# Column-split pipelining of the final feed-forward tile through TensorE, VectorE and ScalarE

A Trainium2 kernel in raw Bass, reviewed for correctness before it was run.

## The reference

~~~python
import numpy as np
import jax
import jax.numpy as jnp
def _softmax(x, axis=-1):
    return jax.nn.softmax(x, axis=axis)
def _gelu(x):
    return jax.nn.gelu(x, approximate=True)
def _silu(x):
    return jax.nn.silu(x)
def _sigmoid(x):
    return jax.nn.sigmoid(x)
def _layernorm(x, axis=-1, eps=1e-05):
    m = jnp.mean(x, axis=axis, keepdims=True)
    v = jnp.var(x, axis=axis, keepdims=True)
    return (x - m) / jnp.sqrt(v + eps)
def _scatter_add(tgt, idx, src, axis=0):
    return tgt.at[idx].add(src)
def _segment_sum(src, seg, n):
    return jax.ops.segment_sum(src, seg, n)
kernel_name = 'mk_recurrent_d1_jaxref_r2_0768df'
def setup_inputs(seed: int=0):
    np.random.seed(seed)
    _w = jnp.asarray
    def _L0_attn_setup():
        import jax, jax.numpy as jnp
        import numpy as np
        B, T, D, R = (8, 1024, 1024, 4)
        key = jax.random.key(seed)
        ks = jax.random.split(key, 9)
        u = jax.random.normal(ks[0], (B, T, D), dtype=jnp.float32)
        a = 3.0 + 0.2 * jax.random.uniform(ks[1], (D,), dtype=jnp.float32)
        b = 0.02 * jax.random.normal(ks[2], (D,), dtype=jnp.float32)
        c = 0.02 * jax.random.normal(ks[3], (D,), dtype=jnp.float32)
        d = 0.02 * jax.random.normal(ks[4], (D,), dtype=jnp.float32)
        gate_w = jax.random.normal(ks[5], (D, D), dtype=jnp.float32) / np.float32(np.sqrt(D))
        gate_b = jnp.zeros((D,), dtype=jnp.float32)
        d_lr_u = 0.02 * jax.random.normal(ks[6], (D, R), dtype=jnp.float32)
        d_lr_v = 0.02 * jax.random.normal(ks[7], (R, D), dtype=jnp.float32)
        return {'u': u, 'a': a, 'b': b, 'c': c, 'd': d, 'gate_w': gate_w, 'gate_b': gate_b, 'd_lr_u': d_lr_u, 'd_lr_v': d_lr_v}
    _L0_attn_in = _L0_attn_setup()
    def _L0_ffn_setup():
        import jax, jax.numpy as jnp
        import numpy as np
        TOP_K = 2
        key = jax.random.key(seed)
        ks = jax.random.split(key, 5)
        B, S, D, INTER, E = (4, 1024, 1024, 1024, 8)
        x = jax.random.normal(ks[0], (B, S, D), dtype=jnp.float32)
        w1 = jax.random.normal(ks[1], (INTER, D), dtype=jnp.float32) * (1.0 / np.sqrt(D))
        w3 = jax.random.normal(ks[2], (INTER, INTER), dtype=jnp.float32) * (1.0 / np.sqrt(INTER))
        w2 = jax.random.normal(ks[3], (D, INTER), dtype=jnp.float32) * (1.0 / np.sqrt(INTER))
        wr = jax.random.normal(ks[4], (E, D), dtype=jnp.float32) * (1.0 / np.sqrt(D))
        return {'x': x, 'w1': w1, 'w3': w3, 'w2': w2, 'wr': wr}
    _L0_ffn_in = _L0_ffn_setup()
    _d = {'L0_attn_u': _L0_attn_in['u'], 'L0_attn_a': _L0_attn_in['a'], 'L0_attn_b': _L0_attn_in['b'], 'L0_attn_c': _L0_attn_in['c'], 'L0_attn_d': _L0_attn_in['d'], 'L0_attn_gate_w': _L0_attn_in['gate_w'], 'L0_attn_gate_b': _L0_attn_in['gate_b'], 'L0_attn_d_lr_u': _L0_attn_in['d_lr_u'], 'L0_attn_d_lr_v': _L0_attn_in['d_lr_v'], 'L0_ffn_w1': _L0_ffn_in['w1'], 'L0_ffn_w3': _L0_ffn_in['w3'], 'L0_ffn_w2': _L0_ffn_in['w2'], 'L0_ffn_wr': _L0_ffn_in['wr']}
    _x0 = _d['L0_attn_u']
    _d['L0_attn_u'] = jax.random.normal(jax.random.fold_in(jax.random.key(seed), 1), (4, 1024, 1024), dtype=_x0.dtype)
    del _x0
    return _d
def reference(L0_attn_u, L0_attn_a, L0_attn_b, L0_attn_c, L0_attn_d, L0_attn_gate_w, L0_attn_gate_b, L0_attn_d_lr_u, L0_attn_d_lr_v, L0_ffn_w1, L0_ffn_w3, L0_ffn_w2, L0_ffn_wr):
    def _L0_attn_ref(u, a, b, c, d, gate_w, gate_b, d_lr_u, d_lr_v):
        import jax, jax.numpy as jnp
        import numpy as np
        B, T, D, R = (8, 1024, 1024, 4)
        Bs, Ts, Ds = u.shape
        rank = d_lr_u.shape[1]
        g = jax.nn.sigmoid(jnp.einsum('btd,ed->bte', u, gate_w) + gate_b)
        u_g = u * g
        aa = jnp.tanh(a)
        u_mean = jnp.mean(u_g, axis=1, keepdims=True)
        d_lr = u_mean @ d_lr_u @ d_lr_v / max(1.0, float(rank))
        d_eff = d + d_lr
        G = jnp.cumprod(jnp.broadcast_to(aa, (Ts, Ds)), axis=0)
        bu = b * u_g
        G_safe = G.at[0].set(jnp.maximum(G[0], 1e-06))
        z = bu / G_safe
        s = G * jnp.cumsum(z, axis=1)
        y = c * s + d_eff * u_g
        return y
    def _L0_ffn_ref(x, w1, w3, w2, wr):
        import jax, jax.numpy as jnp
        import numpy as np
        TOP_K = 2
        B, S, D = x.shape
        xr = x.reshape(-1, D)
        route_probs = jax.nn.softmax(xr @ wr.T, axis=-1)
        routes_k, indices_k = jax.lax.top_k(route_probs, TOP_K)
        gates = routes_k / jnp.sum(routes_k, axis=-1, keepdims=True)
        h = jax.nn.silu(xr @ w1.T)
        h = jax.nn.silu(h @ w3.T)
        h = h @ w2.T
        out = jnp.zeros_like(xr)
        for k in range(TOP_K):
            out = out.at[indices_k[:, k]].add(gates[:, k:k + 1] * h)
        return out.reshape(B, S, D)
    x = L0_attn_u
    xn = _layernorm(x, axis=-1)
    s = _L0_attn_ref(xn, L0_attn_a, L0_attn_b, L0_attn_c, L0_attn_d, L0_attn_gate_w, L0_attn_gate_b, L0_attn_d_lr_u, L0_attn_d_lr_v)
    g = _silu(_L0_ffn_ref(xn, L0_ffn_w1, L0_ffn_w3, L0_ffn_w2, L0_ffn_wr))
    x = x + s * g
    return x
_drawn_inputs = setup_inputs
def setup_inputs(seed=0):
    import zlib
    import numpy as np
    out = dict(_drawn_inputs(seed))
    spreads = {'L0_attn_gate_b': (0.0, 0.8)}
    factors = {'L0_attn_a': 8.0,
     'L0_attn_b': 8.0,
     'L0_attn_c': 8.0,
     'L0_attn_gate_w': 4.385,
     'L0_attn_d_lr_u': 8.0,
     'L0_attn_d_lr_v': 8.0,
     'L0_ffn_w1': 7.842,
     'L0_ffn_w3': 2.955,
     'L0_ffn_wr': 8.0}
    for name, (base, spread) in spreads.items():
        noise = np.random.default_rng([zlib.crc32(name.encode()), seed]).standard_normal(out[name].shape)
        drawn = base * np.exp(spread * noise) if base else spread * noise
        out[name] = jnp.asarray(drawn.astype(out[name].dtype))
    for name, factor in factors.items():
        out[name] = (out[name] * factor).astype(out[name].dtype)
    return out
~~~

## The kernel before

This version passed the check below.

Parts that the change does not touch are left out, as marked.

~~~python
from contextlib import ExitStack
import concourse.bass as bass
from concourse import mybir
P = 128
D = 1024
KT = D // P
TOK = 4096
SEQ = 1024
UT = 1024
HT = 512
E = 8
RANK = 4
EPS = 1e-5
Q = 32
NQ = P // Q
QC = D // NQ
NU = 4
GATE = 4
L2 = 5
NN = L2 + NU
BATCH = (1, 2, 0, 3)
RAW = 2
SOURCE = {L2: 2, L2 + 1: 3, L2 + 2: 0, L2 + 3: 1}
FOLDED = tuple(n for n in SOURCE if SOURCE[n] < RAW)
JOBS = [(u, r) for u in (2, 3, 0, 1) for r in range(KT)] + [("wr", 0)]
JOBS += [("w1", r) for r in range(KT)]
PLACES = 9
BANKS = 5
# ... lines 29 to 31 left out
ALU = mybir.AluOpType
ACT = mybir.ActivationFunctionType
AX = mybir.AxisListType
CA, CB, CC, CD, CG, CU, CV, CW, CN = 0, 8, 16, 24, 32, 40, 72, 104, 360
CHAINS = ((0, 1), (2,), (3, 4), (5, 6))
CHAINS0 = ((0, 1), (3,), (2,), (4,), (5, 6))
OUT_OF = {1: (0, 0), 4: (1, 0), 5: (1, 1), 6: (0, 1)}
AT_OF = {v: k for k, v in OUT_OF.items()}
BLK = {"a": (0, 0), "c": (1, 0), "b": (0, 1), "d": (1, 1)}
LO_PLACE = ("l0", "l1", "f", "b", "c", "a", "d")
X_FROM = ("a", "c", "f", "b", "c", "a", "d")
PLACE = (
# ... lines 44 to 62 left out
TAIL, TAIL_AFTER = 7, 59
# ... lines 64 to 89 left out
TILES = [(n, p, j) for n in range(NN) for p in range(7) for j in range(4)]
# ... lines 91 to 93 left out
HI = counts(*((0, i) for i in (2, 4, 5, 6)), *((n, i) for n in range(1, NN) for i in range(7)))
LO = HI
TS = counts(*((0, k) for k in (2, 4, 1)), *((n, k) for n in range(1, NN) for k in (1, 2, 4, 3)))
SS = counts(*((0, k) for k in (1, 2, 4)), *((w, k) for w in (1, 2) for k in (1, 3, 2, 4)))
WH = counts(*((0, p) for p in (4, 2, 5, 6)), *((1, p) for p in range(5)), (2, 0), (1, 5), (2, 1), (1, 6),
            *((2, p) for p in range(2, 7)))
WO = counts(*((0, p) for p in (2, 4, 5, 6)), *((w, p) for w in (1, 2) for p in range(7)))
LN = counts(*((n, b) for n in range(RAW, GATE) for b in "acbd"))
LQ = counts(*((n, b) for n in range(GATE) for b in "acbd"))
FOLD = counts(*((n, b) for n in FOLDED for b in "acbd"))
PH = counts(*((n, i) for n in range(L2, NN - 1) for i in (1, 4, 5, 6)), *((NN - 1, i) for i in (4, 5, 1, 6)))
GX = counts(*((i, j) for i in OUT_OF for j in range(4)))
MV = counts(*(2 * u + h for u in (2, 3, 0, 1) for h in range(2)))
BACK = (counts(*range(RAW, GATE)), counts(*range(RAW, GATE), *((n, h) for n in FOLDED for h in range(2))))
PIECES = {"a": 4, "c": 2}
PART = counts(*((b, k) for b in "ac" for k in range(PIECES[b])))
HALVES = (slice(0, 2), slice(2, 4))
def program(nc, x, xT, xa, wB, w11, w1, wr, w2T, small, out):
# ... lines 112 to 129 left out
    xh_d = nc.dram_tensor("xh_d", (2, 2, P, 4, HT), F32).ap()
    H_d = nc.dram_tensor("H_d", (NU, 2, 2, P, 4, HT), F32).ap()
    sw_d = nc.dram_tensor("sw_d", (E, 1), F32).ap()
    mv_d = nc.dram_tensor("mv_d", (2 * NU, 2, HT), F32).ap()
    with ExitStack() as ctx:
        def sb(name, shape, dt=F32):
            return ctx.enter_context(nc.sbuf_tensor(name, shape, dt))
        def ps(name, shape):
            return ctx.enter_context(nc.psum_tensor(name, shape, F32))
        def sem(name):
            return ctx.enter_context(nc.semaphore(name))
        def both(name):
            with nc.sbuf_tensor(name + "f", [P, 4, HT], F32) as f:
                pass
            return f, sb(name + "r", [P, 4, HT], F32R)
        with nc.sbuf_tensor("w2f", [P, KT, D], F32) as w2f:
            pass
        W = [(both(f"wh{p}"), both(f"wl{p}")) for p in range(7)]
        X = []
        for q in range(PLACES):
            if q == TAIL:
                with nc.sbuf_tensor("tail", [P, 4, HT], F32) as tail:
                    pass
            X.append(both(f"x{q}"))
        s1 = sb("s1", [P, 4, HT])
        u3 = sb("u3", [P, 4, HT])
        rows = sb("rows", [P, 2, D])
        bcs = [sb(f"bc{h}", [P, 2, HT]) for h in range(2)]
        cst = sb("cst", [P, CN])
        L = sb("L", [P, TOK // P, E])
# ... lines 160 to 196 left out
        Gt, Gi, pr = piece(st0, 128, KT, E), piece(st0, 192, KT, E), piece(st0, 256, KT, RANK)
        xt = rows[:, :, :].rearrange("p a n -> p (a n)").rearrange("p (t n) -> p t n", n=HT)
        wr32 = cst[:, CW:CW + KT * Q].rearrange("p (k e) -> p k e", e=Q)
        tb = tail[:, :, :].rearrange("p a n -> p (a n)")
# ... lines 201 to 203 left out
        yt = lg[:, 0:KT * Q].rearrange("p (k e) -> p k e", e=Q)
        main = [ps(f"main{i}", [P, HT]) for i in range(BANKS)]
        lgp = [ps(f"lgp{i}", [P, HT]) for i in range(2)]
        spare = ps("spare", [P, HT])
        acc = [lgp[1], spare]
        s_row = [sem(f"s_row{i}") for i in range(2)]
# ... lines 210 to 240 left out
        s_fs = sem("s_fs")
        s_mm = sem("s_mm")
        s_pa = sem("s_pa")
        s_p3 = sem("s_p3")
        s_pv = sem("s_pv")
        s_sl = sem("s_sl")
        s_su = [sem(f"s_su{j}") for j in range(4)]
        s_ss = [sem(f"s_ss{j}") for j in range(4)]
        s_sg = [sem(f"s_sg{j}") for j in range(4)]
        s_gx = sem("s_gx")
        s_xt = [sem(f"s_xt{j}") for j in range(4)]
        s_ph = sem("s_ph")
        s_lq = sem("s_lq")
        s_rt = sem("s_rt")
        s_dl = sem("s_dl")
        s_th = sem("s_th")
        s_ac = sem("s_ac")
        s_st2 = sem("s_st2")
        s_mv = sem("s_mv")
        s_mvs = sem("s_mvs")
        s_mvd = sem("s_mvd")
        s_bc = [sem(f"s_bc{h}") for h in range(2)]
        s_hb = sem("s_hb")
        s_um = sem("s_um")
        s_one = sem("s_one")
        s_at = sem("s_at")
        s_att = sem("s_att")
        s_y = sem("s_y")
        s_yt = sem("s_yt")
        s_ye = sem("s_ye")
        s_w2 = sem("s_w2")
        s_x8 = sem("s_x8")
        s_oz = sem("s_oz")
        s_ft = sem("s_ft")
        s_fm = sem("s_fm")
        s_fe = sem("s_fe")
        s_fin = sem("s_fin")
        s_cp = sem("s_cp")
        s_out = sem("s_out")
        rows8 = [slice(Q * q, Q * q + E) for q in range(NQ)]
        def job_buf(q):
            return rows[:, q % 2, :]
        def job_loaded(on, q):
            on.wait_ge(s_row[q % 2], 16 * (q // 2 + 1))
        def job_done(on, q):
            on.wait_ge(s_st2, q + 1)
        def part(v, b, k):
            m = 4 // PIECES[b]
            return v[:, k * m:(k + 1) * m, :]
        def xf(n, name):
            return X[PLACE[n][name][0]][0][:, :, :]
        def xr(n, name):
            return X[PLACE[n][name][0]][1][:, :, :]
        def in_group(v, q):
            return v.rearrange("p (j q i) -> p q j i", q=NQ, i=Q)[:, q, :, :]
        def done(g):
            return 4 * (g + 1)
        def vacated(on, n, name):
            was = PLACE[n][name][1]
            if was is None:
                return
            if was == "T4":
                on.wait_ge(s_t, TS[(0, 4)])
                on.wait_ge(s_hi, HI[(0, 2)])
                on.wait_ge(s_lo, LO[(0, 2)])
            elif was == "T1":
                on.wait_ge(s_t, TS[(0, 1)])
                on.wait_ge(s_lq, LQ[(0, "b")])
# ... lines 309 to 311 left out
            else:
                on.wait_ge(s_mm, done(was))
        def raw_in(on, n, b):
            if n == 0 and b in "ac":
# ... lines 316 to 336 left out
        def part_in(on, b, k):
            on.wait_ge(s_xo0, PART[(b, k)])
            on.wait_ge(s_wo0, PART[(b, k)])
        def mm(n, i, j):
            return 4 * rank(n, i) + j + 1
        def pv(n, i, j):
            return 20 * n + 4 * (i - 2) + j + 1
        def pa(n, i, j):
# ... lines 345 to 347 left out
        def c_buf(n, i, j):
# ... lines 349 to 352 left out
            if i == 6:
                return s1[:, j, :]
            return xf(n, "o")[:, j, :] if n < L2 else xt[:, j, :]
        def c_ready(on, n, i, j):
            if i == 1:
                on.wait_ge(s_pa, pa(n, i, j))
            elif n < RAW:
                on.wait_ge(s_pv, pv(n, i, j))
            else:
                on.wait_ge(s_sl, sl(n, i, j))
        def c_gone(on, n, i, j):
            if n < GATE:
                if i in (1, 5):
                    on.wait_ge(s_su[j], 32 * n + (16 if i == 1 else 32))
                elif i == 6:
                    on.wait_ge(s_ss[j], 16 * n + 16)
                else:
                    on.wait_ge(s_sg[j], 16 * n + 16)
            elif n == GATE:
                on.wait_ge(s_gx, GX[(i, j)])
            else:
                on.wait_ge(s_ph, PH[(n, i)])
        def bank_free(on, n, i, j):
            was = before_in_bank[(n, i, j)]
            if was is None:
                return
            if was[1] < 2:
                on.wait_ge(s_pa, pa(*was))
            elif was[:2] == (0, 3):
                on.wait_ge(s_p3, was[2] + 1)
            else:
                on.wait_ge(s_pv, pv(*was))
        job_at = {at: q for q, at in enumerate(
            [(0, *at) for at in ((3, 3), (4, 1), (4, 3), (5, 0), (5, 2), (6, 0), (6, 1), (6, 3))]
            + [(1, *at) for at in ((0, 1), (0, 3), (1, 2), (2, 1), (2, 3), (3, 2), (4, 1), (5, 1), (6, 0), (6, 2))]
            + [(2, *at) for at in ((0, 1), (0, 3), (1, 2), (2, 1), (2, 3), (3, 0), (3, 2), (4, 1), (5, 1), (6, 0), (6, 2))]
            + [(3, *at) for at in ((0, 1), (0, 3), (1, 1), (1, 3), (2, 2), (3, 0), (3, 2), (4, 1), (5, 0), (5, 2), (6, 0),
                                   (6, 2))])}
        turned_at = {(0, 6, 0): 4, (1, 1, 1): 5, (2, 1, 3): 6, (2, 5, 1): 7, (3, 1, 3): 0, (3, 2, 3): 1, (3, 3, 3): 2,
                     (3, 5, 1): 3}
        back_at = {(0, 6, 1): (2, 0), (1, 1, 2): (2, 1), (2, 2, 0): (3, 0), (2, 5, 2): (3, 1)}
        save_at = {(1, 4, 3): "a", (1, 5, 2): "c", (2, 0, 1): "b", (2, 1, 0): "d"}
        ending = [bank[(NN - 1, 6, j)] for j in range(4)]
        FB = [b for b in range(BANKS) if b not in ending][0]
        made8 = [main[FB][:, 0:P], lgp[0][:, 0:P]]
        fb_user = {}
        for t, b in bank.items():
            fb_user[b] = t
        block = ctx.enter_context(nc.Block())
        @block.sync
        def _(eng):
            on = Waits(eng)
            def row(q):
                if q >= 2:
                    job_done(on, q - 2)
                of, r = JOBS[q]
                if of == "wr":
                    src = wr
                elif of == "w1":
                    src = w1[r * P:(r + 1) * P, :]
                else:
                    r0 = BATCH[of] * SEQ + r * P
                    src = x[r0:r0 + P, :]
                eng.dma_start(job_buf(q)[0:E, :] if of == "wr" else job_buf(q), src).then_inc(s_row[q % 2], 16)
            def sums_out():
                job_done(on, JOBS.index(("wr", 0)))
                eng.dma_start(sw_d, wrs[0:E, :]).then_inc(s_sws, 16)
            def sums_back():
                on.wait_ge(s_sws, 16)
                eng.dma_start(sw[:, :], sw_d.rearrange("e o -> (o e)").partition_broadcast(P)).then_inc(s_swl, 16)
            def first_block(b, k):
                src = xa[k] if b == "a" else part(xT[BATCH[0], 1, 0], b, k)
                eng.dma_start(part(xf(0, b), b, k), src).then_inc(s_x0[b][k], 16)
            def first_weights(b, k):
                eng.dma_start(part(w_from(0, 1), b, k), part(wB[0, 0, 1], b, k)).then_inc(s_w0[b][k], 16)
            def weights(w, p, o, k):
                if w:
                    on.wait_ge(s_mm, done(7 * ((GATE, L2)[w - 1] - 1) + p))
                eng.dma_start(w_f(p, 1), wB[w, o - 1, k - 1]).then_inc(s_wl[p], 16)
            def load(n, b):
# ... lines 433 to 490 left out
            for t in range(4, len(TILES)):
# ... lines 492 to 499 left out
                if n in (GATE, L2) and at == (0, 0):
                    weights(n - 3, 6, 1, 2)
                if GATE <= n < NN - 1:
                    for r in range(8):
                        if at == (r * 6 // 8, r % 2 * 2):
# ... lines 505 to 553 left out
                if n == NN - 1:
# ... lines 555 to 558 left out
                    if at == (3, 1):
                        on.wait_ge(s_mm, done(7 * (NN - 1) + 1))
                        for r in range(2):
                            eng.dma_start(w2f[:, 4 * r:4 * r + 4, :],
# ... lines 563 to 576 left out
        def _(eng):
# ... lines 578 to 582 left out
            count = [3]
            def link(ins):
                count[0] += 1
                ins.then_inc(s_po, 1)
                on.wait_ge(s_po, count[0])
            def deviations(s):
                job_done(on, 4 * MV[s] - 1)
                eng.tensor_scalar(mvu[:, s, 0:4], acs[:, s, 0, :], 1.0 / D, None, ALU.mult)
                link(eng.tensor_scalar(mvu[:, s, 4:8], acs[:, s, 1, :], 1.0 / D, EPS, ALU.mult, ALU.add))
                eng.tensor_tensor(mvu[:, s, 4:8], mvu[:, s, 4:8], mhalf[:, :], ALU.pow).then_inc(s_mv, 1)
            for s in MV:
# ... lines 594 to 596 left out
            eng.memset(y[:, :, E:Q], 0.0).then_inc(s_y, 1)
            on.wait_ge(s_mm, done(TAIL_AFTER))
            eng.memset(tb[:, 0:D + QC], 0.0).then_inc(s_oz, 1)
        @block.scalar
        def _(eng):
            on = Waits(eng)
            count = [0]
            def link(ins):
                count[0] += 1
                ins.then_inc(s_ac, 1)
                on.wait_ge(s_ac, count[0])
            on.wait_ge(s_po, 1)
            eng.activation(nm[:, :], mhalf[:, 0:1], ACT.Silu)
            for k in range(PIECES["a"]):
                eng.dma_start(part(w_from(0, 0), "a", k), w11[k]).then_inc(s_w0["a"][k], 16)
# ... lines 612 to 628 left out
            def first_weights(b, k):
                p = "ac".index(b)
                on.wait_ge(s_w0[b][k], 16)
                if (b, k) == ("a", 0):
                    eng.activation(w_r(0, 0)[:, 0, 2 * P:HT], w_from(0, 0)[:, 0, 2 * P:HT], ACT.Copy).then_inc(s_wh0, 1)
                    return
                eng.activation(part(w_r(p, 0), b, k), part(w_from(0, p), b, k), ACT.Copy).then_inc(s_wh0, 1)
# ... lines 636 to 644 left out
            def activated(n, b):
                on.wait_ge(s_fd, FOLD[(n, b)])
                eng.activation(xf(n, b), xf(n, b), ACT.Silu, scale=-1.0).then_inc(s_fs, 1)
            def high(n, i):
                vacated(on, n, f"h{i}")
# ... lines 650 to 656 left out
                    on.wait_ge(s_wl[p], wloads[(w, p)])
                else:
                    on.wait_ge(s_s, SS[(w, {5: 1, 2: 2, 3: 3, 6: 4}[p])])
                if (w, p) == (0, 6):
                    on.wait_ge(s_wo, WO[(0, 2)])
                eng.activation(w_r(p, 0), w_from(w, p), ACT.Copy).then_inc(s_wh, 1)
            def evict(n, i, j):
                bk = main[bank[(n, i, j)]][:, :]
                if i == 0:
                    on.wait_ge(s_mm, mm(n, i, j))
                    if n:
                        c_gone(on, n - 1, 6, j)
                    eng.activation(s1[:, j, :], bk, ACT.Copy).then_inc(s_pa, 1)
                elif (n, i) == (0, 3):
                    on.wait_ge(s_mm, mm(n, i, j))
                    c_gone(on, 0, 1, j)
                    eng.activation(u3[:, j, :], bk, ACT.Copy).then_inc(s_p3, 1)
                elif i == 1:
                    on.wait_ge(s_mm, mm(n, i, j))
                    if n >= L2:
                        vacated(on, n, "p")
                    elif n:
                        c_gone(on, n - 1, 5, j)
                    if n == GATE:
                        on.wait_ge(s_hb, 1)
                        eng.activation(c_buf(n, i, j), bk, ACT.Tanh, bias=hb[:, j:j + 1], scale=0.5).then_inc(s_pa, 1)
                    elif n < RAW:
                        eng.activation(c_buf(n, i, j), bk, ACT.Copy).then_inc(s_pa, 1)
                    else:
                        eng.activation(c_buf(n, i, j), bk, ACT.Silu).then_inc(s_pa, 1)
                elif i in OUT_OF and n >= RAW:
                    on.wait_ge(s_pv, pv(n, i, j))
                    c, o = c_buf(n, i, j), OUT_OF[i][0]
                    if n == GATE:
                        on.wait_ge(s_hb, 1)
                        eng.activation(c, c, ACT.Tanh, bias=hb[:, 4 * o + j:4 * o + j + 1], scale=0.5).then_inc(s_sl, 1)
                    else:
                        eng.activation(c, c, ACT.Silu).then_inc(s_sl, 1)
            def store(n, i, j):
                if n < GATE and i in OUT_OF:
                    c_ready(on, n, i, j)
                    o, h = OUT_OF[i]
                    eng.dma_start(H_d[n, o, h, :, j, :], c_buf(n, i, j)).then_inc(
                        s_ss[j] if i == 6 else s_sg[j] if i == 4 else s_su[j], 16)
            for k in range(PIECES["a"]):
                if k:
                    first_block("a", k)
                first_weights("a", k)
            first_block("c", 0)
            first_weights("c", 0)
            first_block("c", 1)
            for j in range(4):
                evict(0, 0, j)
            first_weights("c", 1)
            for e in range(2):
                weights3(e)
            for e in range(2):
                high3(e)
            for t in range(4, len(TILES)):
                n, p, j = TILES[t]
                at, m = (p, j), n + 1
# ... lines 718 to 768 left out
                if m in FOLDED:
# ... lines 770 to 772 left out
                    if at == (5, 2):
                        activated(m, "c")
                elif m < NN:
                    if at == (5, 0):
                        high(m, 0)
# ... lines 778 to 793 left out
                if (n, p, j) in job_at:
                    row_sums(job_at[(n, p, j)])
            evict(NN - 1, 6, 3)
            for e in range(2):
                on.wait_ge(s_fm, e + 1)
                eng.activation(gate8[:, e * P:(e + 1) * P], made8[e], ACT.Silu).then_inc(s_fe, 1)
            on.wait_ge(s_fin, 2)
            q = NQ - 1
            eng.dma_start(out[0:E, q * QC:(q + 1) * QC], fin[rows8[q], :]).then_inc(s_out, 16)
        @block.tensor
        def _(eng):
            on = Waits(eng)
            def three(o, sh, sl_, mh, ml, first, last):
                eng.matmul(o, sh, mh, start=first, stop=False, skip_group_check=True)
                eng.matmul(o, sh, ml, start=False, stop=False, skip_group_check=True)
                return eng.matmul(o, sl_, mh, start=False, stop=last, skip_group_check=True)
            def warm(idle, times):
                on.wait_ge(s_one, 1)
                for q in range(times):
                    eng.matmul(idle[:, q % 4 * P:(q % 4 + 1) * P], ones, ones, start=True, stop=True)
            def first_product(k):
                xh, xl = xr(0, "h0"), xr(0, "l0")
                wh, wl = w_r(0, 0), w_r(0, 1)
                out_of = [main[bank[(0, 0, j)]][:, :] for j in range(4)]
                js = [slice(j * P, (j + 1) * P) for j in range(4)]
                if k == 3:
                    part_in(on, "a", k)
                    for j in range(4):
                        three(out_of[j], wh[:, k, js[j]], wl[:, k, js[j]], xh[:, k, :], xl[:, k, :], False,
                              False).then_inc(s_mm, 1)
                    return
                if k == 0:
# ... lines 826 to 828 left out
                for j in range(4):
                    if k == 0 and j < 2:
                        on.wait_ge(s_wc, j + 1)
                    else:
                        on.wait_ge(s_wh0, PART[("a", k)])
                    eng.matmul(out_of[j], wh[:, k, js[j]], xh[:, k, :], start=(k == 0), stop=False, skip_group_check=True)
                on.wait_ge(s_xo0, PART[("a", k)])
                for j in range(4):
                    eng.matmul(out_of[j], wh[:, k, js[j]], xl[:, k, :], start=False, stop=False, skip_group_check=True)
                on.wait_ge(s_wo0, PART[("a", k)])
                for j in range(4):
                    eng.matmul(out_of[j], wl[:, k, js[j]], xh[:, k, :], start=False, stop=False, skip_group_check=True)
            def second_product(k):
                xh, xl = xr(0, "h1"), xr(0, "l1")
                wh, wl = w_r(1, 0), w_r(1, 1)
                part_in(on, "c", k * PIECES["c"] // 4)
                for j in range(4):
                    bank_free(on, 0, 1, j)
                    js = slice(j * P, (j + 1) * P)
                    ins = three(main[bank[(0, 1, j)]][:, :], wh[:, k, js], wl[:, k, js], xh[:, k, :], xl[:, k, :],
                                False, k == 3)
                    if k == 3:
                        ins.then_inc(s_mm, 1)
            def product(n, i, j):
                w = layer_of(n)
                o = main[bank[(n, i, j)]][:, :]
                bank_free(on, n, i, j)
                if (n, i) != (0, 3):
                    w_in(on, w, i)
                    x_in(on, n, i)
                xh, xl = xr(n, f"h{i}"), xr(n, lo_place(n, i))
                wh, wl = w_r(i, 0), w_r(i, 1)
                js = slice(j * P, (j + 1) * P)
                begins, ends = (i in [c[e] for c in chains(n)] for e in (0, -1))
                for k in range(4):
                    if (n, i) == (0, 3):
                        on.wait_ge(s_wz, k // 2 + 1)
                        on.wait_ge(s_lz, k // 2 + 1)
                    first, last = begins and k == 0, ends and k == 3
                    if n < L2:
                        ins = three(o, wh[:, k, js], wl[:, k, js], xh[:, k, :], xl[:, k, :], first, last)
                    else:
                        ins = three(o, xh[:, k, js], xl[:, k, js], wh[:, k, :], wl[:, k, :], first, last)
                ins.then_inc(s_mm, 1)
            def logits(n, b):
                kh, h = BLK[b]
                on.wait_ge(s_cst, 16)
                raw_in(on, n, b)
                if n and kh == 0:
                    on.wait_ge(s_rt, 2 * n + h - 1)
                for k in range(4):
                    for q in range(NQ):
                        ins = eng.matmul(lgp[h][Q * q:Q * (q + 1), 0:P].rearrange("p (j i) -> p j i", i=Q),
                                         wr32[:, 4 * kh + k, :], in_group(xf(n, b)[:, k, :], q),
                                         start=(kh == 0 and k == 0), stop=(kh == 1 and k == 3))
                ins.then_inc(s_lq, 1)
            def aggregate(n, i, of):
                o, h = OUT_OF[i]
                on.wait_ge(s_pz, 2)
                on.wait_ge(s_rt, 2 * NU)
                u = SOURCE[n]
                for j in of:
                    c_ready(on, n, i, j)
                    for q in range(NQ):
                        ins = eng.matmul(acc[o][Q * q:Q * (q + 1), 0:P].rearrange("p (k i) -> p k i", i=Q),
                                         Pz[:, 8 * u + 4 * h + j, :], in_group(c_buf(n, i, j), q),
                                         start=(n == L2 and h == 0 and j == 0), stop=(n == NN - 1 and h == 1 and j == 3))
                return ins
            def last_product(o, e):
                on.wait_ge(s_w2, 32)
                on.wait_ge(s_ft, 2 - o)
                on.wait_ge(s_pv, pv(*fb_user[FB]))
                on.wait_ge(s_yt, 1)
                for k in range(4 * o, 4 * o + 4):
                    for q in range(NQ):
                        r = q * QC + P * e
                        ins = eng.matmul(made8[e][Q * q:Q * (q + 1), :], tb[:, Q * k:Q * (k + 1)], w2f[:, k, r:r + P],
                                         start=(k == 4), stop=(k == 3))
                return ins
            warm(spare, 8)
            for k in range(4):
# ... lines 910 to 932 left out
            for i in (4, 5, 1, 6):
                aggregate(NN - 1, i, range(4)).then_inc(s_ph, 1)
            for e in range(2):
                last_product(1, e)
# ... lines 937 to 939 left out
        def _(eng):
            on = Waits(eng)
            count = [0]
            def link(ins):
                count[0] += 1
                ins.then_inc(s_dv, 1)
                on.wait_ge(s_dv, count[0])
            def tt(o, a, b, op):
# ... lines 948 to 997 left out
            def fold(n, b):
# ... lines 999 to 1002 left out
                job_done(on, len(JOBS) - 1)
                mean, rstd = bcs[1][:, 0, :], bcs[1][:, 1, :].unsqueeze(1).to_broadcast([P, 4, HT])
                for j in range(4):
                    o = 4 * kh + j
                    ins = eng.scalar_tensor_tensor(v[:, j, :], mean, ws[:, o:o + 1], v[:, j, :], ALU.mult, ALU.subtract)
                link(ins)
                tt(v, v, rstd, ALU.mult).then_inc(s_fd, 1)
            def low(n, i):
# ... lines 1011 to 1026 left out
            def x_sum(n, k):
# ... lines 1028 to 1030 left out
                if (n, k) == (0, 2):
                    raw_in(on, 0, "a")
                    on.wait_ge(s_hq, 2)
                    on.wait_ge(s_lz, 2)
                    tt(f, f, a, ALU.add).then_inc(s_t, 1)
                elif k == 1:
                    raw_in(on, n, "a")
# ... lines 1038 to 1082 left out
            def w_sum(w, k):
                def lo_of(p):
                    return w_f(p, 1)
                if k == 1:
                    if w == 0:
                        on.wait_ge(s_sd, 2)
                        on.wait_ge(s_wl[4], wloads[(0, 4)])
                        tt(lo_of(5), lo_of(5), lo_of(4), ALU.add).then_inc(s_s, 1)
                    else:
                        for p in (3, 4):
                            on.wait_ge(s_wl[p], wloads[(w, p)])
                        on.wait_ge(s_mm, done(7 * ((GATE, L2)[w - 1] - 1) + 5))
                        tt(lo_of(5), lo_of(3), lo_of(4), ALU.add).then_inc(s_s, 1)
                elif k == 3:
                    on.wait_ge(s_wl[2], wloads[(w, 2)])
                    on.wait_ge(s_s, SS[(w, 1)])
                    tt(lo_of(3), lo_of(2), lo_of(3), ALU.subtract).then_inc(s_s, 1)
                elif k == 2:
                    on.wait_ge(s_s, SS[(w, 1)])
                    if w:
                        on.wait_ge(s_s, SS[(w, 3)])
                    tt(w_from(w, 2), lo_of(5), lo_of(2), ALU.subtract).then_inc(s_s, 1)
                else:
                    on.wait_ge(s_s, SS[(w, 2)])
                    if w == 0:
                        on.wait_ge(s_wo0, PART[("c", 1)])
                    else:
                        on.wait_ge(s_wl[6], wloads[(w, 6)])
                    tt(lo_of(6), lo_of(6), w_from(w, 2), ALU.subtract).then_inc(s_s, 1)
            def low_weights(w, p):
                on.wait_ge(s_wh, WH[(w, p)])
                if p == 2:
                    on.wait_ge(s_s, SS[(w, 4 if w else 2)])
                elif p == 5:
                    on.wait_ge(s_s, SS[(w, 2)])
                elif p == 4:
                    on.wait_ge(s_s, SS[(w, 1)])
                tt(w_r(p, 1), w_from(w, p), w_r(p, 0).bitcast(F32), ALU.subtract).then_inc(s_wo, 1)
            def evict(n, i, j):
                if i < 2 or (n, i) == (0, 3):
                    return
                bk = main[bank[(n, i, j)]][:, :]
                on.wait_ge(s_mm, mm(n, i, j))
                old = s1[:, j, :]
                dst = old
                if i == 2:
                    on.wait_ge(s_pa, pa(n, 0, j))
                elif i == 3:
                    on.wait_ge(s_pv, pv(n, 2, j))
                    if n < L2:
                        c_gone(on, n, 1, j)
                    else:
                        c_gone(on, n - 1, 5, j)
                    dst = u3[:, j, :]
                elif i == 4:
                    if n < L2:
                        vacated(on, n, "o")
                    elif n == L2:
                        on.wait_ge(s_gx, 16)
                    else:
                        c_gone(on, n - 1, 4, j)
                    dst = c_buf(n, 4, j)
                    if n == 0:
                        on.wait_ge(s_pv, pv(0, 3, j))
                        old = u3[:, j, :]
                elif i == 5:
                    old = u3[:, j, :]
                    dst = old
                    on.wait_ge(s_pv, pv(n, 3, j))
                tt(dst, old, bk, ALU.add).then_inc(s_pv, 1)
            def upper(j):
                on.wait_ge(s_p3, j + 1)
                on.wait_ge(s_pv, pv(0, 2, j))
                tt(u3[:, j, :], u3[:, j, :], s1[:, j, :], ALU.add).then_inc(s_pv, 1)
            def gated(i, j):
                k = GX[(i, j)] - 1
# ... lines 1159 to 1163 left out
                first8 = (u3 if i == 1 else xf(GATE, "o"))[:, :, 0:E]
                ins = eng.scalar_tensor_tensor(buf, buf, 1.0, xt[:, k % 4, :], ALU.add, ALU.mult,
                                               accum_out=us[:, h, e:e + 1])
                if h == 0 and j == 3:
                    link(ins)
                    ins = eng.tensor_scalar(ug8[:, 4 * o:4 * o + 4, :], first8, 0.5, None, ALU.mult)
                ins.then_inc(s_gx, 1)
            def logits_turned(c):
                on.wait_ge(s_lq, 2 * (c + 1))
# ... lines 1173 to 1189 left out
            def two_greatest():
# ... lines 1191 to 1194 left out
                for r in range(2):
# ... lines 1196 to 1200 left out
                    if r == 0:
                        link(eng.scalar_tensor_tensor(rest, chosen[0], -3.0e38, of, ALU.mult, ALU.add))
                        of = rest
                tt(dl, top[:, 0, :], top[:, 1, :], ALU.subtract).then_inc(s_dl, 1)
            def shares():
                on.wait_ge(s_th, 1)
                on.wait_ge(s_pz, 1)
                eng.tensor_scalar(g12[:, 0, :], th, 0.5, 0.5, ALU.mult, ALU.add)
                link(eng.tensor_scalar(g12[:, 1, :], th, -0.5, 0.5, ALU.mult, ALU.add))
                tt(chosen[0], chosen[0], each(g12[:, 0, :]), ALU.mult)
                link(tt(chosen[1], chosen[1], each(g12[:, 1, :]), ALU.mult))
                tt(Pz[:, :, 0:E], chosen[0], chosen[1], ALU.add).then_inc(s_pz, 1)
            def mean_of_gated():
                on.wait_ge(s_cst, 16)
                on.wait_ge(s_gx, 16)
                link(tt(um[:, :], us[:, 0, :], us[:, 1, :], ALU.add))
                link(eng.tensor_scalar(um[:, :], um[:, :], 0.5 / SEQ, None, ALU.mult))
                du = cst[:, CU:CU + KT * RANK].rearrange("p (k r) -> p k r", r=RANK)
                link(tt(pr[:, :, :], du, um[:, :].unsqueeze(2).to_broadcast([P, KT, RANK]), ALU.mult))
                eng.tensor_reduce(prs[:, :], pr[:, :, :].rearrange("p k r -> p r k"), AX.X, ALU.add).then_inc(s_um, 1)
            def attention():
                on.wait_ge(s_at, 1)
                link(eng.tensor_copy(rr[:, :], lgp[0][:, 0:RANK]))
                dv = cst[:, CV:CV + KT * RANK].rearrange("p (k r) -> p k r", r=RANK)
                link(tt(pr[:, :, :], dv, rr[:, :].unsqueeze(1).to_broadcast([P, KT, RANK]), ALU.mult))
                link(eng.tensor_reduce(de[:, :], pr[:, :, :], AX.X, ALU.add))
                link(eng.scalar_tensor_tensor(de[:, :], de[:, :], 1.0 / max(1.0, float(RANK)), cst[:, CD:CD + KT],
                                              ALU.mult, ALU.add))
                on.wait_ge(s_hb, 2)
                link(eng.tensor_copy(Gt[:, :, 0], aa[:, :]))
# ... lines 1231 to 1240 left out
                for t in range(1, E):
                    link(tt(y[:, :, t], y[:, :, t], y[:, :, t - 1], ALU.add))
                link(tt(y8s, y8s, Gt[:, :, :], ALU.mult))
                link(tt(y8s, y8s, col(CC), ALU.mult))
                link(tt(ug8[:, :, :], ug8[:, :, :], de[:, :].unsqueeze(2).to_broadcast([P, KT, E]), ALU.mult))
                link(tt(y8s, y8s, ug8[:, :, :], ALU.add))
                on.wait_ge(s_y, 1)
                eng.transpose(yt[:, :, :].rearrange("p k e -> p (k e)"), y[:, :, :].rearrange("p k e -> p (k e)")).then_inc(s_yt, 1)
            def aggregate_turned(o):
                on.wait_ge(s_ph, PH[(NN - 1, 5 if o else 6)])
                on.wait_ge(s_oz, 1)
                eng.transpose(o32[o], acc[o][:, 0:P]).then_inc(s_ft, 1)
# ... lines 1253 to 1409 left out
            for e in range(2):
                of = slice(e * P, (e + 1) * P)
                on.wait_ge(s_fe, e + 1)
                link(tt(fin[:, of], gate8[:, of], y8[:, of], ALU.mult))
                tt(fin[:, of], fin[:, of], x8[:, of], ALU.add).then_inc(s_fin, 1)
def kernel(**inputs):
    import numpy as np
# ... lines 1417 to 1438 left out
    args = [nc.dram_tensor(n, a.shape, mybir.dt.from_np(a.dtype), kind="ExternalInput").ap() for n, a in arrays.items()]
    out = nc.dram_tensor("out", (TOK, D), F32, kind="ExternalOutput").ap()
# ... lines 1441 to 1444 left out
~~~

## The change

The last product tile of the last unit, `(NN - 1, 6, 3)`, sits on the critical path before the final aggregation. The change cuts its 512 output columns into two halves, `COLS[0]` and `COLS[1]`. The first half can then be added into `s1` and passed through Silu while TensorE still computes the second half. Two new semaphores, `s_half` and `s_halfv`, hand the first half from TensorE to VectorE and from VectorE to ScalarE, and the existing counts `s_mm`, `s_pv` and `s_sl` still mark the whole tile.

~~~diff
--- before.py
+++ after.py
@@ -274,8 +274,10 @@
         s_ft = sem("s_ft")
         s_fm = sem("s_fm")
         s_fe = sem("s_fe")
         s_fin = sem("s_fin")
+        s_half = sem("s_half")
+        s_halfv = sem("s_halfv")
         s_cp = sem("s_cp")
         s_out = sem("s_out")
         rows8 = [slice(Q * q, Q * q + E) for q in range(NQ)]
         def job_buf(q):
@@ -391,8 +393,10 @@
         turned_at = {(0, 6, 0): 4, (1, 1, 1): 5, (2, 1, 3): 6, (2, 5, 1): 7, (3, 1, 3): 0, (3, 2, 3): 1, (3, 3, 3): 2,
                      (3, 5, 1): 3}
         back_at = {(0, 6, 1): (2, 0), (1, 1, 2): (2, 1), (2, 2, 0): (3, 0), (2, 5, 2): (3, 1)}
         save_at = {(1, 4, 3): "a", (1, 5, 2): "c", (2, 0, 1): "b", (2, 1, 0): "d"}
+        LAST = (NN - 1, 6, 3)
+        COLS = [slice(e * HT // 2, (e + 1) * HT // 2) for e in range(2)]
         ending = [bank[(NN - 1, 6, j)] for j in range(4)]
         FB = [b for b in range(BANKS) if b not in ending][0]
         made8 = [main[FB][:, 0:P], lgp[0][:, 0:P]]
         fb_user = {}
@@ -683,8 +687,13 @@
                     elif n < RAW:
                         eng.activation(c_buf(n, i, j), bk, ACT.Copy).then_inc(s_pa, 1)
                     else:
                         eng.activation(c_buf(n, i, j), bk, ACT.Silu).then_inc(s_pa, 1)
+                elif (n, i, j) == LAST:
+                    on.wait_ge(s_halfv, 1)
+                    eng.activation(s1[:, j, COLS[0]], s1[:, j, COLS[0]], ACT.Silu)
+                    on.wait_ge(s_pv, pv(n, i, j))
+                    eng.activation(s1[:, j, COLS[1]], s1[:, j, COLS[1]], ACT.Silu).then_inc(s_sl, 1)
                 elif i in OUT_OF and n >= RAW:
                     on.wait_ge(s_pv, pv(n, i, j))
                     c, o = c_buf(n, i, j), OUT_OF[i][0]
                     if n == GATE:
@@ -859,8 +868,15 @@
                 xh, xl = xr(n, f"h{i}"), xr(n, lo_place(n, i))
                 wh, wl = w_r(i, 0), w_r(i, 1)
                 js = slice(j * P, (j + 1) * P)
                 begins, ends = (i in [c[e] for c in chains(n)] for e in (0, -1))
+                if (n, i, j) == LAST:
+                    for e in range(2):
+                        for k in range(4):
+                            ins = three(o[:, COLS[e]], xh[:, k, js], xl[:, k, js], wh[:, k, COLS[e]], wl[:, k, COLS[e]],
+                                        False, k == 3)
+                        ins.then_inc(s_mm if e else s_half, 1)
+                    return
                 for k in range(4):
                     if (n, i) == (0, 3):
                         on.wait_ge(s_wz, k // 2 + 1)
                         on.wait_ge(s_lz, k // 2 + 1)
@@ -1121,8 +1137,14 @@
             def evict(n, i, j):
                 if i < 2 or (n, i) == (0, 3):
                     return
                 bk = main[bank[(n, i, j)]][:, :]
+                if (n, i, j) == LAST:
+                    on.wait_ge(s_half, 1)
+                    tt(s1[:, j, COLS[0]], s1[:, j, COLS[0]], bk[:, COLS[0]], ALU.add).then_inc(s_halfv, 1)
+                    on.wait_ge(s_mm, mm(n, i, j))
+                    tt(s1[:, j, COLS[1]], s1[:, j, COLS[1]], bk[:, COLS[1]], ALU.add).then_inc(s_pv, 1)
+                    return
                 on.wait_ge(s_mm, mm(n, i, j))
                 old = s1[:, j, :]
                 dst = old
                 if i == 2:
~~~

## The check

The check is the build for the chip, then a run in the instruction-level simulator with its race detector on. The run must end, and the outputs must be finite and agree with the reference within bounds. The ways it can end:

A. it passes
B. a data race: two accesses to the same memory (SBUF, PSUM or DRAM) that nothing orders, a PSUM bank conflict among them
C. a semaphore race: a wait that different increments can meet, or an increment or clear that is not ordered with a wait and can change what the wait sees
D. deadlock or hang: instructions wait on each other for ever, whether the build finds the cycle, the simulator stops, or the run times out
E. NaN or inf turns up in an output or on the way
F. wrong values: finite, but they differ from the reference by more than the check allows
G. a read of memory that was never written or still holds another tile's data, or an access out of bounds
H. the build refuses the kernel: no space, an operand or instruction that the hardware rules do not allow, or a check of the builder such as low-precision accumulation
I. the chip stops the program with an error

## The review, before the run

**Riskiest place: the PSUM bank of the last tile.** `main` is allocated as `ps(f"main{i}", [P, HT])` with `HT = 512` in fp32. That is 2 KiB per partition, exactly one bank, so both halves of `o` lie in the same bank on all 128 partitions.

The new TensorE code issues 12 matmuls into `o[:, COLS[0]]`, and the last of them increments `s_half`. It then goes straight on with 12 matmuls into `o[:, COLS[1]]`, with no wait between the two.

VectorE does `on.wait_ge(s_half, 1)` and then `tt(s1[:, j, COLS[0]], s1[:, j, COLS[0]], bk[:, COLS[0]], ALU.add)`. Its read of bytes 0–1023 of the bank is therefore released just as TensorE starts writing bytes 1024–2047. The 12 remaining matmuls are ordered neither before nor after that read. The overlap is the purpose of the change, so it will occur.

The addresses are disjoint but the bank and quadrants are not. The Trainium skill's page "PSUM — Partial Sum Buffer" says that two engines on one bank and quadrant at once collide even on disjoint columns. It adds that the hardware does not arbitrate, and that semaphores must guard by bank and quadrant, not by address.

The visible parts of the earlier code keep this discipline:
- Where TensorE continues a chain in a bank that has just been read, as in products 0→1 and 5→6, `bank_free` makes it wait for `s_pa` or `s_pv`.
- `made8` puts its two halves in different banks, `main[FB]` and `lgp[0]`, so one can be read while the other is written.
- `logits` waits on `s_rt` before it writes `lgp[h]` again.

The new split is the only visible place where a reader and TensorE share a bank with nothing between them.

**The second half.** VectorE waits for `mm(n, i, j)`, which follows the last matmul. TensorE has then finished with the bank, so this read is safe.

**Semaphore counts.**
- `s_half` and `s_halfv` each get one increment and one wait at 1.
- `s_mm` still gets one increment for the tile (`s_mm if e else s_half`), `s_pv` one and `s_sl` one. Hence `mm`, `pv` and `sl` keep their values, and `aggregate` still sees the whole tile through `c_ready`.
- The first Silu has no increment, but the second follows it in ScalarE's order and carries `s_sl`. The old code relies on the same pattern in `shares` and `deviations`.

**Deadlock.** The waits form the chain TensorE → VectorE → ScalarE, and the new TensorE branch never waits on either consumer. No cycle is added.

**SBUF order on `s1`.**
- Before the first half, TensorE has passed `bank_free` for `(n, 6, j)`, the wait for product 5's eviction. That eviction waited for `pv(n, 3, j)`, which waited for `pv(n, 2, j)`. The old contents of `s1` are therefore complete when `s_half` fires.
- VectorE's second add writes `COLS[1]` while ScalarE works in place on `COLS[0]`. These are disjoint SBUF columns, where no bank rule applies.

**Accumulation.** Tile 6 ends the chain `(5, 6)`, so `begins` is false and `first` was already false for every `k`. Passing `False` keeps the bits set by product 5, and each half accumulates onto its own columns. `stop` at `k == 3` in each half is covered by `skip_group_check=True`.

**Shapes and operands.** `COLS` is 0:256 and 256:512. For `n >= L2` the stationary operand is `xh`/`xl` and the moving one is `wh`/`wl`. The new call matches that and slices moving and output columns alike. `w_in`, `x_in` and `bank_free` still run before the branch.

**Numerics.** Each output column gets the same products in the same `k` order. Silu is elementwise, so splitting it changes nothing.

**Build.** Two more semaphores and a few more instructions are added, with no new SBUF or PSUM space. A refusal is unlikely.

The place that deserves the least trust is VectorE's `COLS[0]` read, gated only by `s_half`. The remaining doubt is whether the race detector judges PSUM by bank or by byte.

Chances: A 14%, B 79%, C 1%, D 1%, E 0.5%, F 1.5%, G 1%, H 1%, I 1%.

Forecast: B

## The result

The version failed with a data race.

~~~text
PsumBankConflict: PSUM bank conflict (core 0): DVE READ(main2) and the earlier PE WRITE(main2) both use PSUM bank 2, partitions 0-31, and nothing orders them: the earlier instruction is PE instruction #3493 and engine DVE is only synchronized with PE instructions through #3481. Two engines may not access one 2048-byte PSUM bank within the same 32-partition quadrant at the same time, reads included and whether or not their bytes overlap (here partitions 0-127 on PE and 0-127 on DVE): the bank is one single-ported RAM per partition and the hardware does not arbitrate. On trn2 the NEFF runs to completion and NRT reports TRAINIUM_NC_ERROR_TYPE_PSUM_COLLISION (NRT_EXEC_COMPLETED_WITH_ERR, code 1004), a colliding read can return corrupted data and a colliding Activation or DVE write is mostly dropped; measured for every pairing of a PE write, an Activation read or write and a DVE read or write in one block, clean across quadrants and across banks. Order the two with a semaphore wait, or put them on different banks. (neuron-cc's scheduler fences such pairs, in a pass concourse does not run; Tile serializes the accesses to each PSUM bank.)
Prior Instruction I-5295 :  PE Matmult out=[dt.float32@main2_set+256:[[512, 128], [1, 256]]] in=[dt.float32r@wh6r_set+1792:[[2048, 128], [1, 256]], dt.float32r@x0r_set+1920:[[2048, 128], [1, 128]]] start_tensor_calc=False stop_tensor_calc=True tile_size=(128, 128) tile_position=(0, 0)  update:S[s_mm]++1
Current Instruction I-6642 : DVE TensorTensor wait:S[s_half]>=1 out=[dt.float32@s1_set+1536:[[2048, 128], [1, 256]]] in=[dt.float32@s1_set+1536:[[2048, 128], [1, 256]], dt.float32@main2_set:[[512, 128], [1, 256]]] op=AluOpType.add  update:S[s_halfv]++1
~~~

## The repair

A later version passed the same check. Against the failing version:

~~~diff
--- before.py
+++ after.py
@@ -269,20 +269,18 @@
         s_yt = sem("s_yt")
         s_ye = sem("s_ye")
         s_w2 = sem("s_w2")
         s_x8 = sem("s_x8")
         s_oz = sem("s_oz")
         s_ft = sem("s_ft")
         s_fm = sem("s_fm")
         s_fe = sem("s_fe")
         s_fin = sem("s_fin")
-        s_half = sem("s_half")
-        s_halfv = sem("s_halfv")
         s_cp = sem("s_cp")
         s_out = sem("s_out")
         rows8 = [slice(Q * q, Q * q + E) for q in range(NQ)]
         def job_buf(q):
             return rows[:, q % 2, :]
         def job_loaded(on, q):
             on.wait_ge(s_row[q % 2], 16 * (q // 2 + 1))
         def job_done(on, q):
             on.wait_ge(s_st2, q + 1)
@@ -388,20 +386,18 @@
             [(0, *at) for at in ((3, 3), (4, 1), (4, 3), (5, 0), (5, 2), (6, 0), (6, 1), (6, 3))]
             + [(1, *at) for at in ((0, 1), (0, 3), (1, 2), (2, 1), (2, 3), (3, 2), (4, 1), (5, 1), (6, 0), (6, 2))]
             + [(2, *at) for at in ((0, 1), (0, 3), (1, 2), (2, 1), (2, 3), (3, 0), (3, 2), (4, 1), (5, 1), (6, 0), (6, 2))]
             + [(3, *at) for at in ((0, 1), (0, 3), (1, 1), (1, 3), (2, 2), (3, 0), (3, 2), (4, 1), (5, 0), (5, 2), (6, 0),
                                    (6, 2))])}
         turned_at = {(0, 6, 0): 4, (1, 1, 1): 5, (2, 1, 3): 6, (2, 5, 1): 7, (3, 1, 3): 0, (3, 2, 3): 1, (3, 3, 3): 2,
                      (3, 5, 1): 3}
         back_at = {(0, 6, 1): (2, 0), (1, 1, 2): (2, 1), (2, 2, 0): (3, 0), (2, 5, 2): (3, 1)}
         save_at = {(1, 4, 3): "a", (1, 5, 2): "c", (2, 0, 1): "b", (2, 1, 0): "d"}
-        LAST = (NN - 1, 6, 3)
-        COLS = [slice(e * HT // 2, (e + 1) * HT // 2) for e in range(2)]
         ending = [bank[(NN - 1, 6, j)] for j in range(4)]
         FB = [b for b in range(BANKS) if b not in ending][0]
         made8 = [main[FB][:, 0:P], lgp[0][:, 0:P]]
         fb_user = {}
         for t, b in bank.items():
             fb_user[b] = t
         block = ctx.enter_context(nc.Block())
         @block.sync
         def _(eng):
@@ -682,23 +678,18 @@
                     elif n:
                         c_gone(on, n - 1, 5, j)
                     if n == GATE:
                         on.wait_ge(s_hb, 1)
                         eng.activation(c_buf(n, i, j), bk, ACT.Tanh, bias=hb[:, j:j + 1], scale=0.5).then_inc(s_pa, 1)
                     elif n < RAW:
                         eng.activation(c_buf(n, i, j), bk, ACT.Copy).then_inc(s_pa, 1)
                     else:
                         eng.activation(c_buf(n, i, j), bk, ACT.Silu).then_inc(s_pa, 1)
-                elif (n, i, j) == LAST:
-                    on.wait_ge(s_halfv, 1)
-                    eng.activation(s1[:, j, COLS[0]], s1[:, j, COLS[0]], ACT.Silu)
-                    on.wait_ge(s_pv, pv(n, i, j))
-                    eng.activation(s1[:, j, COLS[1]], s1[:, j, COLS[1]], ACT.Silu).then_inc(s_sl, 1)
                 elif i in OUT_OF and n >= RAW:
                     on.wait_ge(s_pv, pv(n, i, j))
                     c, o = c_buf(n, i, j), OUT_OF[i][0]
                     if n == GATE:
                         on.wait_ge(s_hb, 1)
                         eng.activation(c, c, ACT.Tanh, bias=hb[:, 4 * o + j:4 * o + j + 1], scale=0.5).then_inc(s_sl, 1)
                     else:
                         eng.activation(c, c, ACT.Silu).then_inc(s_sl, 1)
             def store(n, i, j):
@@ -863,24 +854,23 @@
                 o = main[bank[(n, i, j)]][:, :]
                 bank_free(on, n, i, j)
                 if (n, i) != (0, 3):
                     w_in(on, w, i)
                     x_in(on, n, i)
                 xh, xl = xr(n, f"h{i}"), xr(n, lo_place(n, i))
                 wh, wl = w_r(i, 0), w_r(i, 1)
                 js = slice(j * P, (j + 1) * P)
                 begins, ends = (i in [c[e] for c in chains(n)] for e in (0, -1))
-                if (n, i, j) == LAST:
-                    for e in range(2):
-                        for k in range(4):
-                            ins = three(o[:, COLS[e]], xh[:, k, js], xl[:, k, js], wh[:, k, COLS[e]], wl[:, k, COLS[e]],
-                                        False, k == 3)
-                        ins.then_inc(s_mm if e else s_half, 1)
+                if (n, i) == (NN - 1, 6):
+                    for k in range(4):
+                        for of in (slice(0, HT // 2), slice(HT // 2, HT)):
+                            ins = three(o[:, of], xh[:, k, js], xl[:, k, js], wh[:, k, of], wl[:, k, of], False, k == 3)
+                    ins.then_inc(s_mm, 1)
                     return
                 for k in range(4):
                     if (n, i) == (0, 3):
                         on.wait_ge(s_wz, k // 2 + 1)
                         on.wait_ge(s_lz, k // 2 + 1)
                     first, last = begins and k == 0, ends and k == 3
                     if n < L2:
                         ins = three(o, wh[:, k, js], wl[:, k, js], xh[:, k, :], xl[:, k, :], first, last)
                     else:
@@ -1132,24 +1122,18 @@
                 elif p == 5:
                     on.wait_ge(s_s, SS[(w, 2)])
                 elif p == 4:
                     on.wait_ge(s_s, SS[(w, 1)])
                 tt(w_r(p, 1), w_from(w, p), w_r(p, 0).bitcast(F32), ALU.subtract).then_inc(s_wo, 1)
             def evict(n, i, j):
                 if i < 2 or (n, i) == (0, 3):
                     return
                 bk = main[bank[(n, i, j)]][:, :]
-                if (n, i, j) == LAST:
-                    on.wait_ge(s_half, 1)
-                    tt(s1[:, j, COLS[0]], s1[:, j, COLS[0]], bk[:, COLS[0]], ALU.add).then_inc(s_halfv, 1)
-                    on.wait_ge(s_mm, mm(n, i, j))
-                    tt(s1[:, j, COLS[1]], s1[:, j, COLS[1]], bk[:, COLS[1]], ALU.add).then_inc(s_pv, 1)
-                    return
                 on.wait_ge(s_mm, mm(n, i, j))
                 old = s1[:, j, :]
                 dst = old
                 if i == 2:
                     on.wait_ge(s_pa, pa(n, 0, j))
                 elif i == 3:
                     on.wait_ge(s_pv, pv(n, 2, j))
                     if n < L2:
                         c_gone(on, n, 1, j)
~~~

## Which parts matter

Each of these was run through the same check:

- only the part of the repair at lines 691 to 695 (from `elif (n, i, j) == LAST:`) of the failing version: failed with a data race, as before
- only the part of the repair at lines 872 to 877 (from `if (n, i, j) == LAST:`) of the failing version: deadlocked ("DeadlockException: Deadlock detected! / simulate(): machine quiescent with 27 timeline(s) still parked — deadlock: /   core 0 I-1392: parked on SemWait { wait: SyncWait { sync_type: semaphore, id: 211, ant_name: Some("s_halfv"), wait_mode: sem_ge_imm, wait_value: Some(1), wait_reg: None }, receive_overhead_ns: 8 }")
- only the part of the repair at lines 1141 to 1146 (from `if (n, i, j) == LAST:`) of the failing version: deadlocked ("DeadlockException: Deadlock detected! / simulate(): machine quiescent with 26 timeline(s) still parked — deadlock: /   core 0 I-1392: parked on SemWait { wait: SyncWait { sync_type: semaphore, id: 211, ant_name: Some("s_halfv"), wait_mode: sem_ge_imm, wait_value: Some(1), wait_reg: None }, receive_overhead_ns: 8 }")
- the repair without its part at lines 278 to 279 (from `s_half = sem("s_half")`) of the failing version: passed the check
- the repair without its part at lines 397 to 398 (from `LAST = (NN - 1, 6, 3)`) of the failing version: passed the check

## Why

**The fault.** The failing version lets VectorE read half of a PSUM bank while TensorE is still writing the other half.

In `product`, the `LAST` branch runs `for e in range(2)` over `for k in range(4)`, and each `three` issues three matmuls. That is 4 × 3 = 12 matmuls into `o[:, COLS[0]]`, then 12 into `o[:, COLS[1]]`. The increment `ins.then_inc(s_mm if e else s_half, 1)` sits on the last matmul of each half, so `s_half` fires after the first 12. TensorE goes straight on, with no wait before the second 12.

In `evict`, VectorE does `on.wait_ge(s_half, 1)` and then reads `bk[:, COLS[0]]`. It is ordered after the first 12 matmuls and against none of the second 12.

The message shows exactly this gap. VectorE is synchronized with TensorE through #3481, while the conflicting write is #3493, and 3493 − 3481 = 12, the size of the second half. That write carries `update:S[s_mm]++1`, so it is the last matmul of the second half (`e = 1`). Its output starts at `main2_set+256` and covers 256 elements. The read starts at `main2_set` and also covers 256.

The columns are disjoint, but `main` tensors are `[P, HT]` fp32 with `HT = 512`. That is 2048 bytes per partition, one whole bank, so both accesses use bank 2 on partitions 0–127. The message says the rule holds "whether or not their bytes overlap".

**What the repair does.**
- In `evict` it deletes the `LAST` branch. VectorE then takes the general path, `on.wait_ge(s_mm, mm(n, i, j))`, before its one read. That wait follows the last matmul of the tile, so TensorE is done with the bank. This orders the pair that raced.
- In ScalarE's `evict` it deletes the branch that waits on `s_halfv`, so the tile uses `s_pv` as the others do.
- In `product` it keeps a column split, now for all four tiles of `(NN - 1, 6)`. The halves alternate inside `k`, and one `s_mm` increment follows both. Only TensorE touches the bank until then.

**What the part runs show.**
- The ScalarE part alone still races, because VectorE's early read is unchanged.
- The `evict` part alone removes the only increment of `s_halfv`. ScalarE still stands at `on.wait_ge(s_halfv, 1)`, and the run deadlocks on that wait.
- The `product` part alone removes the only increment of `s_half`. VectorE's `on.wait_ge(s_half, 1)` comes before its add that increments `s_halfv`, so `s_halfv` never rises. ScalarE's wait on it is the one printed in the deadlock.
- The declarations of `s_half` and `s_halfv`, and the definitions of `LAST` and `COLS`, play no part: leaving either in place still passed.

**What is not settled.** No run combines the VectorE and ScalarE parts while keeping the failing `product`. By reading, that should suffice, since `s_mm` already follows the second half and `s_half` would simply have no waiter (not run). Another small change would keep both halves and put the `s_mm` wait ahead of the first add in `evict`. By reading, that would order the pair too, but would give up VectorE's overlap with TensorE (not run). Putting the two halves in different banks would keep the overlap, but tile 6 accumulates onto product 5's sums in the same bank, so the second half would need its own bank from product 5 on, if one were free (not run). The runs do not show why the repair keeps the column split on TensorE.

## On a chip

It would do harm on a chip: TensorE goes on writing the bank at the moment the read is released, so the two are likely to meet; where they do, the read can return wrong data and the run ends with a PSUM collision error (1004). This rests on the Trainium skill's page "PSUM — Partial Sum Buffer", which reports such pairs measured on trn2 at disjoint columns, and on the tool's message, which says the same.

## The review in hindsight

The review was right and named the pair the tool reported. The deciding step was to size the tensor: `HT = 512` in fp32 is "exactly one bank". It then asked what orders the second 12 matmuls against the `s_half`-gated read: "The 12 remaining matmuls are ordered neither before nor after that read." Its count of 12 equals the gap between #3481 and #3493.

The doubt it kept, "whether the race detector judges PSUM by bank or by byte", is answered by the message for accesses of two engines: by bank and 32-partition quadrant.

Its clearances of semaphore counts and deadlock concern the failing version as a whole, and the run contradicts none of them. One support is thinner than it sounds. The claim that `s1` is complete when `s_half` fires goes through `bank_free` and `before_in_bank`, whose table is not printed. The chain `(5, 6)` supports it, but the table itself could not be checked. This did not affect the forecast.

## What to carry to other kernels

When a PSUM tile is split so that one engine starts reading early, check whether the part read and the part still being written share a 2 KiB bank and a 32-partition quadrant. Disjoint columns are not enough. A semaphore on the first part orders the reader only after that part, so count the writes the producer issues after that increment. When undoing a handoff between several engines, check that no wait outlives its only increment, and that another wait still orders the data once both are gone: two of the partial repairs here turned the race into a deadlock.
